# A change to a kernel

A Trainium2 kernel in Tile for eight cores. Each change is traced through the code before it is run; then its result is given, and at the end why.

## The inputs

From the reference program:

~~~python
kernel_name = 'mk_adaln_d1_jaxref_r8_c24b73'
~~~

The reference program's inputs, by name, type and shape, before any split over the cores:

~~~text
L0_attn_x: bfloat16 [4, 512, 256]
L0_attn_wq: bfloat16 [256, 256]
L0_attn_wk: bfloat16 [256, 256]
L0_attn_wv: bfloat16 [256, 256]
L0_attn_wo: bfloat16 [256, 256]
L0_ffn_gate_w: bfloat16 [32, 256]
L0_ffn_gate_up_proj: bfloat16 [32, 192, 256]
L0_ffn_down_proj: bfloat16 [32, 256, 96]
L0_ffn_shared_gate_w: bfloat16 [512, 256]
L0_ffn_shared_up_w: bfloat16 [512, 256]
L0_ffn_shared_down_w: bfloat16 [256, 512]
L0_ffn_shared_expert_gate_w: bfloat16 [1, 256]
L0_c: bfloat16 [4, 256]
L0_wmod: bfloat16 [256, 1536]
~~~

## The kernel

This version passes the check below.

~~~python
import concourse.bass as bass
import concourse.tile as tile
from concourse import mybir
from concourse.masks import make_identity
AF = mybir.ActivationFunctionType
ALU = mybir.AluOpType
AX = mybir.AxisListType
ET = mybir.EngineType
BF = mybir.dt.bfloat16
F32 = mybir.dt.float32
I32 = mybir.dt.int32
HEADROOM = 80.0
MAX_SPREAD = 148.0
FLAG_BITS = 0x3F7D70A4
EARLY = 3
GROUPS = [list(range(8))]
SIDES = ("left", "right")
def input_shard_spec():
    allc = ("core_a", "core_b", "hbm")
    return {
        "L0_attn_x": (("core_a", "core_b"), None, None),
        "L0_c": (("core_a", "core_b"), None),
        "L0_ffn_gate_up_proj": (allc, None, None),
        "L0_ffn_down_proj": (allc, None, None),
        "L0_ffn_shared_gate_w": (allc, None),
        "L0_ffn_shared_up_w": (allc, None),
        "L0_ffn_shared_down_w": (None, allc),
    }
def kernel(tc, ins, outs):
    nc = tc.nc
    x = ins["L0_attn_x"]
    wq, wk, wv, wo = (ins["L0_attn_w" + s] for s in "qkvo")
    gw = ins["L0_ffn_gate_w"]
    gu = ins["L0_ffn_gate_up_proj"]
    dn = ins["L0_ffn_down_proj"]
    sgw, suw, sdw = ins["L0_ffn_shared_gate_w"], ins["L0_ffn_shared_up_w"], ins["L0_ffn_shared_down_w"]
    segw = ins["L0_ffn_shared_expert_gate_w"]
    cin, wmod = ins["L0_c"], ins["L0_wmod"]
    out = outs[0]
    import contextlib
    with contextlib.ExitStack() as st:
        man = contextlib.ExitStack()
        man.enter_context(tc.manual_schedule(engines={ET.PE, ET.Activation, ET.DVE, ET.Pool}))
        cp = st.enter_context(tc.tile_pool(name="const", bufs=1))
        wp = st.enter_context(tc.tile_pool(name="work", bufs=2))
        pa = st.enter_context(tc.tile_pool(name="pacc", bufs=2, space=bass.MemoryType.PSUM))
        pt = st.enter_context(tc.tile_pool(name="ptp", bufs=2, space=bass.MemoryType.PSUM))
        pbx = [contextlib.ExitStack() for _ in range(2)]
        pbs = [pbx[i].enter_context(tc.tile_pool(name=f"pbig{i}", bufs=1, space=bass.MemoryType.PSUM, side=SIDES[i])) for i in range(2)]
        pms = [None, None]
        def to_moe(i):
            pbx[i].close()
            pms[i] = st.enter_context(tc.tile_pool(name=f"pmoe{i}", bufs=2, space=bass.MemoryType.PSUM, side=SIDES[i]))
        def big(i):
            return pbs[i % 2].tile([128, 1024], F32, name="big", tag="big")
        def acc():
            return pa.tile([128, 512], F32, name="acc", tag="acc")
        def tp(shape, dt):
            return pt.tile(shape, dt, name="tp", tag="tp")
        x_sb = cp.tile([128, 4, 256], BF, name="x_sb")
        xv = x[0].rearrange("(t p) d -> p t d", p=128)
        nc.sync.dma_start(out=x_sb[:, 0:2], in_=xv[:, 0:2])
        nc.scalar.dma_start(out=x_sb[:, 2:4], in_=xv[:, 2:4])
        w_sb = {nm: cp.tile([128, 2, 256], BF, name="w_sb_" + nm) for nm in "kqvo"}
        def wload(eng, nm, w):
            eng.dma_start(out=w_sb[nm][:], in_=w.rearrange("(b p) i -> p b i", p=128))
        cT = cp.tile([128, 2], BF, name="cT")
        nc.scalar.dma_start(out=cT[:], in_=cin[0].rearrange("(k p) -> p k", p=128))
        wload(nc.sync, "k", wk)
        wload(nc.scalar, "q", wq)
        wm = cp.tile([128, 2, 1536], BF, name="wm")
        wmv = wmod.rearrange("(k p) j -> p k j", p=128)
        gu_sb = cp.tile([128, 6, 256], BF, name="gu_sb")
        nc.sync.dma_start(out=wm[:, :, 0:512], in_=wmv[:, :, 0:512])
        nc.sync.dma_start(out=gu_sb[:], in_=gu.rearrange("e n d -> (e n) d").rearrange("(j p) d -> p j d", p=128))
        wload(nc.sync, "v", wv)
        dn_sb = cp.tile([128, 4, 2, 96], BF, name="dn_sb")
        nc.sync.dma_start(out=dn_sb[:].rearrange("p e b f -> p (e b) f"),
                          in_=dn.rearrange("e n d -> (e n) d").rearrange("(j p) d -> p j d", p=128))
        nc.sync.dma_start(out=wm[:, :, 512:1536], in_=wmv[:, :, 512:1536])
        sh_sb = cp.tile([128, 256], BF, name="sh_sb")
        nc.sync.dma_start(out=sh_sb[0:64], in_=sgw[:, :])
        nc.sync.dma_start(out=sh_sb[64:128], in_=suw[:, :])
        sd_sb = cp.tile([128, 2, 64], BF, name="sd_sb")
        nc.sync.dma_start(out=sd_sb[:], in_=sdw.rearrange("(b p) f -> p b f", p=128))
        gw_sb = cp.tile([33, 256], BF, name="gw_sb")
        nc.sync.dma_start(out=gw_sb[0:32], in_=gw[:, :])
        nc.sync.dma_start(out=gw_sb[32:33], in_=segw[:, :])
        wload(nc.sync, "o", wo)
        pid_sp = nc.sync.partition_id()
        own_sp = pid_sp % 2
        x_own = cp.tile([128, 2, 256], BF, name="x_own")
        nc.sync.dma_start(out=x_own[:], in_=x[0, bass.ds(own_sp * 256, 256), :].rearrange("(t p) d -> p t d", p=128))
        own_pe = nc.tensor.partition_id() % 2
        own_off = own_pe * 256
        wz = cp.tile([128, 512], BF, name="wz")
        ws = cp.tile([128, 1], F32, name="ws")
        wqT = cp.tile([128, 2, 16, 32], BF, name="wqT")
        wkT = cp.tile([128, 2, 16, 32], BF, name="wkT")
        identf = cp.tile([128, 128], F32, name="identf")
        ident = cp.tile([128, 128], BF, name="ident")
        mhalf = cp.tile([128, 4], F32, name="mhalf")
        ones16 = cp.tile([128, 1], F32, name="ones16")
        head = cp.tile([128, 1], F32, name="head")
        hmask = cp.tile([128, 4, 32], BF, name="hmask")
        bones = cp.tile([128, 80], F32, name="bones")
        bo4 = cp.tile([128, 4], F32, name="bo4")
        vaug = cp.tile([128, 4, 16, 17], BF, name="vaug")
        sel = cp.tile([128, 9, 128], BF, name="sel")
        modB = cp.tile([128, 6], F32, name="modB")
        gb = cp.tile([128, 256], F32, name="gb")
        gbr = cp.tile([128, 256], F32, name="gbr")
        gbm = cp.tile([128, 256], F32, name="gbm")
        gbn = cp.tile([128, 256], F32, name="gbn")
        screp = cp.tile([128, 2, 128], BF, name="screp")
        woT = cp.tile([128, 2, 256], BF, name="woT")
        gwf = cp.tile([128, 256], BF, name="gwf")
        cbs = [cp.tile([128, 128], BF, name=f"cb{t}") for t in range(2)]
        sdd = cp.tile([128, 2, 2, 64], BF, name="sdd")
        gwT = cp.tile([128, 2, 33], BF, name="gwT")
        gs_sb = cp.tile([128, 4, 4, 128], BF, name="gs_sb")
        ds_sb = cp.tile([128, 4, 256], BF, name="ds_sb")
        mv = cp.tile([128, 4, 2], F32, name="mv")
        h_tok = cp.tile([128, 4, 256], BF, name="h_tok")
        rstd = cp.tile([128, 4], F32, name="rstd")
        vcp, acp, gcp = nc.vector.tensor_copy, nc.scalar.copy, nc.gpsimd.tensor_copy
        def warm(n, cols=512):
            p = pt.tile([128, 512], F32, name="tp", tag="tp")
            for _ in range(n):
                nc.tensor.matmul(p[:, 0:cols], wz[:, 0:128], wz[:, 0:cols], start=True, stop=True)
        nc.vector.memset(wz[:], 0.0)
        nc.scalar.activation(ws[:], wz[:, 0:1], AF.Tanh)
        make_identity(nc, identf[:])
        nc.gpsimd.memset(mhalf[:], -0.5)
        nc.gpsimd.memset(bones[:], 0.0)
        nc.gpsimd.memset(hmask[:], 0.0)
        warm(6)
        nc.vector.memset(wkT[:], 0.0)
        nc.vector.memset(wqT[:], 0.0)
        qM = cp.tile([128, 2, 4, 4, 128], BF, name="qM")
        nc.gpsimd.memset(qM[:, 0, 2:4], 0.0)
        nc.gpsimd.memset(qM[:, 1], 0.0)
        bst = [cp.tile([128, 6], F32, name=f"bst{i}") for i in range(4)]
        def bn(i):
            nc.vector.bn_stats(bst[i][:], x_sb[:, i, :])
        def aggr(i):
            nc.vector.bn_aggr(mv[:, i, :], bst[i][:])
        def rs(i):
            nc.vector.tensor_scalar(rstd[:, i:i + 2], mv[:, i:i + 2, 1], 1e-5, None, op0=ALU.add)
            nc.gpsimd.tensor_tensor(rstd[:, i:i + 2], rstd[:, i:i + 2], mhalf[:, 0:2], op=ALU.pow)
        def norm(i):
            nc.vector.tensor_scalar(h_tok[:, i, :], x_sb[:, i, :], mv[:, i, 0:1], rstd[:, i:i + 1],
                                    op0=ALU.subtract, op1=ALU.mult)
        def wtr(nm, alloc=None):
            p = (alloc or tp)([128, 2, 256], BF)
            for k in range(2):
                for b in range(2):
                    nc.tensor.transpose(p[:, k, b * 128:(b + 1) * 128], w_sb[nm][:, b, k * 128:(k + 1) * 128], ident[:])
            return p
        def wev(p, dst, padded, engs):
            for k in range(2):
                if padded:
                    engs[k](dst[:, k, :, 0:16], p[:, k, :].rearrange("p (h d) -> p h d", d=16))
                else:
                    engs[k](dst[:, k, :], p[:, k, :])
        vcp(ident[:], identf[:])
        bn(0)
        bn(1)
        aggr(0)
        bn(2)
        aggr(1)
        rs(0)
        bn(3)
        aggr(2)
        aggr(3)
        rs(2)
        nc.vector.tensor_reduce(ones16[:], identf[:, 16:128:32], axis=AX.X, op=ALU.add)
        nc.vector.tensor_reduce(bo4[:], identf[:].rearrange("p (g r) -> p g r", g=4)[:, :, 0:16], axis=AX.X, op=ALU.add)
        nc.vector.tensor_scalar(head[:], ones16[:], HEADROOM, None, op0=ALU.mult)
        hc = cp.tile([128, 2], F32, name="hc")
        nc.vector.tensor_scalar(hc[:], cT[:], 0.5, None, op0=ALU.mult)
        thc = cp.tile([128, 2], F32, name="thc")
        nc.scalar.activation(thc[:], cT[:], AF.Tanh, scale=0.5)
        norm(0)
        norm(1)
        sc = cp.tile([128, 2], BF, name="sc")
        nc.vector.scalar_tensor_tensor(sc[:], thc[:], 1.0, hc[:], op0=ALU.add, op1=ALU.mult)
        wev(wtr("k"), wkT, True, (acp, acp))
        wev(wtr("q"), wqT, True, (acp, acp))
        norm(2)
        norm(3)
        modA = cp.tile([128, 4], F32, name="modA")
        pmA = tp([128, 4], F32)
        for q in range(2):
            for b in range(2):
                for k in range(2):
                    nc.tensor.matmul(pmA[:, 2 * q + b:2 * q + b + 1], wm[:, k, q * 256 + b * 128:q * 256 + b * 128 + 128],
                                     sc[:, k:k + 1], start=k == 0, stop=k == 1)
        vcp(modA[:, 0:2], pmA[:, 0:2])
        nc.vector.tensor_scalar(modA[:, 2:4], pmA[:, 2:4], 1.0, None, op0=ALU.add)
        vcp(hmask[:, :, 16], bo4[:])
        vcp(bones[:].rearrange("p (b r) -> p b r", r=20)[:, :, 0:4], bo4[:].unsqueeze(1).to_broadcast([128, 4, 4]))
        mine = [cp.tile([128, 3, 2, 128], BF, name=f"mine{k}") for k in range(2)]
        mine_d = cp.tile([128, 768], BF, name="mine_d")
        mine_s = cp.tile([128, 512], BF, name="mine_s")
        every = [cp.tile([128, 8, 768], BF, name=f"every{k}") for k in range(2)]
        every_d = cp.tile([128, 8, 768], BF, name="every_d")
        every_s = cp.tile([128, 8, 512], BF, name="every_s")
        def gutr(k):
            p = tp([128, 768], BF)[:] if k else pa.tile([128, 1024], BF, name="acc", tag="acc")[:, 0:768]
            for j in range(6):
                nc.tensor.transpose(p[:, j * 128:(j + 1) * 128], gu_sb[:, j, k * 128:(k + 1) * 128], ident[:])
            return p.rearrange("p (e g f c) -> p g f e c", e=4, g=2, f=3)
        def guev(p, k, g, cpy):
            cpy(mine[k][:, :, g, :].rearrange("p f (e c) -> p f e c", e=4), p[:, g])
        def spread(f, dst, src):
            with tc.collective(replica_groups=GROUPS, shared_outs=[dst[:]], sems=1, stream="w%d" % f) as cc:
                (recv,) = cc.sems
                inc = cc.remote_dma_broadcast_einops(dst[:], src, remote_sem=recv, repeat="R p f -> S p R f")
                cc.wait_inc(recv, inc, acquire=[dst[:]])
        hT = cp.tile([128, 2, 512], BF, name="hT")
        hb = [pbs[i].tile([128, 2048], BF, name="big", tag="big") for i in range(2)]
        hp = [hb[k][:, 0:512] for k in range(2)]
        def htr(i):
            for k in range(2):
                nc.tensor.transpose(hp[k][:, i * 128:(i + 1) * 128], h_tok[:, i, k * 128:(k + 1) * 128], ident[:])
        wvT = cp.tile([128, 2, 256], BF, name="wvT")
        dcp = cp.tile([128, 2, 3, 4, 32], BF, name="dcp")
        for i in range(4):
            htr(i)
        nc.vector.tensor_scalar(hT[:, 0, :], hp[0], modA[:, 2:3], modA[:, 0:1], op0=ALU.mult, op1=ALU.add)
        nc.scalar.activation(hT[:, 1, :], hp[1], AF.Identity, scale=modA[:, 3:4], bias=modA[:, 1:2])
        hold = {}
        pmS = cp.tile([128, 6], F32, name="pmS")
        def mod_a(qi):
            misc, q = hold["misc"], (3, 4, 2)[qi]
            for b in range(2):
                for k in range(2):
                    nc.tensor.matmul(misc[:, 2 * qi + b:2 * qi + b + 1], wm[:, k, q * 256 + b * 128:q * 256 + b * 128 + 128],
                                     sc[:, k:k + 1], start=k == 0, stop=k == 1)
        def mod_ev():
            vcp(pmS[:], hold["misc"][:, 0:6])
        def gwt_pe():
            for k in range(2):
                nc.tensor.matmul(hold["misc"][:, 64 + 33 * k:97 + 33 * k], gwf[:, k * 128:(k + 1) * 128], ident[:, 0:33], start=True, stop=True)
        def gwt_dve():
            vcp(gwT[:].rearrange("p k e -> p (k e)"), hold["misc"][:, 64:130])
        def gb_pe():
            p = hold["gb"] = acc()[:, 0:256]
            for k in range(2):
                nc.tensor.matmul(p, screp[:, k, :], wm[:, k, 1280:1536], start=k == 0, stop=k == 1)
        def gb_act():
            acp(gbr[:], hold["gb"])
        def mod_dve():
            sg = cp.tile([128, 2], F32, name="sga")
            mg = cp.tile([128, 2], F32, name="mga")
            src = pmS[:, 4:6]
            nc.vector.tensor_scalar(sg[:], src, 0.0, 2.0, op0=ALU.is_ge, op1=ALU.mult)
            nc.vector.tensor_scalar(mg[:], src, 0.25, None, op0=ALU.max)
            vcp(modB[:, 0:2], pmS[:, 0:2])
            nc.vector.scalar_tensor_tensor(mg[:], src, -1.0, mg[:], op0=ALU.mult, op1=ALU.max)
            nc.vector.tensor_scalar(modB[:, 2:4], pmS[:, 2:4], 1.0, None, op0=ALU.add)
            nc.vector.scalar_tensor_tensor(modB[:, 4:6], sg[:], -1.0, mg[:], op0=ALU.add, op1=ALU.mult)
            for b in range(2):
                nc.vector.tensor_scalar(w_sb["o"][:, b, :], w_sb["o"][:, b, :], modB[:, 4 + b:5 + b], None, op0=ALU.mult)
        nc.gpsimd.memset(vaug[:, :, :, 16:17], 1.0)
        kT = cp.tile([128, 4, 512], BF, name="kT")
        qT = cp.tile([128, 4, 256], BF, name="qT")
        kab = cp.tile([128, 4], F32, name="kab")
        ksum = cp.tile([128, 4], F32, name="ksum")
        qab = cp.tile([128, 4, 256], BF, name="qab")
        ubd = cp.tile([128, 4, 128], BF, name="ubd")
        def kproj(b, p):
            for k in range(2):
                nc.tensor.matmul(p, wkT[:, k, 4 * b:4 * b + 4, :].rearrange("p h d -> p (h d)"), hT[:, k, :], start=k == 0, stop=k == 1)
        def kevac(b, p, on_act):
            if on_act:
                nc.scalar.activation(kT[:, b, :], p, AF.Identity, bias=ones16[:], accum_out=ksum[:, b:b + 1])
            else:
                nc.vector.tensor_scalar(kT[:, b, :], p, ones16[:], 0.0, op0=ALU.add, op1=ALU.add, accum_out=ksum[:, b:b + 1])
        def kmax_r(b, eng=nc.vector):
            eng.tensor_reduce(kab[:, b:b + 1], kT[:, b, :], axis=AX.X, op=ALU.max, apply_absolute_value=True)
        def kmax_p(b, p):
            nc.vector.tensor_reduce(kab[:, b:b + 1], p, axis=AX.X, op=ALU.max, apply_absolute_value=True)
        def kmax_u(b):
            nc.vector.tensor_scalar(ubd[:, b, :], hmask[:].rearrange("p g r -> p (g r)"), kab[:, b:b + 1], -1.0, op0=ALU.mult, op1=ALU.mult)
        def kmax(b):
            kmax_r(b)
            kmax_u(b)
        pq = {}
        def qproj(b, slot):
            for k in range(2):
                nc.tensor.matmul(pq[b], wqT[:, k, 4 * b:4 * b + 4, :].rearrange("p h d -> p (h d)"),
                                 hT[:, k, bass.ds(own_off, 256)], start=slot == 0 and k == 0, stop=k == 1, skip_group_check=True)
        def qabs(b, src, n=1):
            nc.scalar.activation(qab[:, b:b + n, :].rearrange("p b q -> p (b q)"), src, AF.Abs)
        def bound(b):
            nc.tensor.matmul(pq[b], ubd[:, b, :], qab[:, b, :], start=False, stop=True, skip_group_check=True)
        def vproj(i2):
            p = tp([128, 2, 256], F32)
            for j in range(2):
                i = 2 * i2 + j
                for k in range(2):
                    nc.tensor.matmul(p[:, j, :], hT[:, k, i * 128:(i + 1) * 128], wvT[:, k, :], start=k == 0, stop=k == 1)
            return p
        def vevac(i2, p, cpy):
            cpy(vaug[:, 2 * i2:2 * i2 + 2, :, 0:16], p[:].rearrange("p t (h d) -> p t h d", d=16))
        units = [(t, b, gp) for t in range(2) for b in range(4) for gp in range(2)]
        sbuf = {}
        pv = {}
        def masked(u):
            return u >= 4
        def qmask(t, b, cpy=gcp, gs=range(4)):
            for g in gs:
                cpy(qM[32 * g:32 * g + 32, t, b, g, :], qT[32 * g:32 * g + 32, b, t * 128:(t + 1) * 128])
        def scores(u, s):
            t, b, gp = units[u]
            for kt in range(4):
                if masked(u):
                    nc.tensor.matmul(s[:, kt * 256:(kt + 1) * 256], kT[:, b, kt * 128:(kt + 1) * 128],
                                     qM[:, t, b, 2 * gp:2 * gp + 2, :].rearrange("p g q -> p (g q)"), start=True, stop=True)
                    continue
                for j in range(2):
                    g = 2 * gp + j
                    nc.tensor.matmul(s[:, j * 512 + kt * 128:j * 512 + (kt + 1) * 128],
                                     kT[32 * g:32 * g + 32, b, kt * 128:(kt + 1) * 128],
                                     qT[32 * g:32 * g + 32, b, t * 128:(t + 1) * 128], start=True, stop=True)
        def weigh(u, s, pr):
            nc.scalar.activation(pr[:], s[:], AF.Exp)
        def values(u, pr):
            t, b, gp = units[u]
            for j in range(2):
                h = 4 * b + 2 * gp + j
                for kt in range(4):
                    o = kt * 256 + j * 128 if masked(u) else j * 512 + kt * 128
                    nc.tensor.matmul(pv[t][:, h * 17:h * 17 + 17], pr[:, o:o + 128], vaug[:, kt, h, :], start=kt == 0, stop=kt == 3)
        prs = {}
        def expo(u):
            prs[u] = wp.tile([128, 1024], BF, name="pr", bufs=10)
            weigh(u, sbuf[u], prs[u])
        def snext(u, busy=0):
            sbuf[u] = big(u)
            if busy:
                nc.tensor.matmul(sbuf[u][:, 0:busy], wz[:, 0:128], wz[:, 0:busy], start=True, stop=True)
            scores(u, sbuf[u])
        def dum(t):
            if t not in pv:
                pv[t] = acc()
            for _ in range(2):
                nc.tensor.matmul(pv[t][:, 272:512], wz[:, 0:128], wz[:, 0:240], start=True, stop=True)
        def val(u):
            if units[u][0] not in pv:
                pv[units[u][0]] = acc()
            values(u, prs[u])
        def unit(u):
            expo(u)
            if u + 2 < len(units):
                snext(u + 2)
            val(u)
        def qevac(b, on_act=False):
            if on_act:
                nc.scalar.activation(qT[:, b, :], pq[b], AF.Identity, bias=head[:])
            else:
                nc.vector.tensor_scalar(qT[:, b, :], pq[b], head[:], None, op0=ALU.add)
        bonesv = bones[:, 0:64].rearrange("p (b h) -> p b h", h=16)
        kbd = cp.tile([128, 4, 128], BF, name="kbd")
        kmean = cp.tile([128, 4], F32, name="kmean")
        nmx = cp.tile([128, 1], F32, name="nmx")
        bnd = cp.tile([1, 1], F32, name="bnd")
        def check_a(part):
            if part == 0:
                nc.vector.tensor_scalar(kmean[:], ksum[:], 0.0, None, op0=ALU.max)
                nc.vector.scalar_tensor_tensor(kmean[:], ksum[:], -1.0, kmean[:], op0=ALU.mult, op1=ALU.max)
            else:
                nc.vector.scalar_tensor_tensor(kmean[:], kmean[:], 1.0 / 512.0, kab[:], op0=ALU.mult, op1=ALU.add)
                nc.vector.scalar_tensor_tensor(kbd[:, :, 0:16], bonesv, 1.0 / MAX_SPREAD, kmean[:].unsqueeze(2).to_broadcast([128, 4, 16]), op0=ALU.mult, op1=ALU.mult)
        def check_b():
            pc = hold["misc"]
            for b in range(4):
                nc.tensor.matmul(pc[:, 256:512], kbd[:, b], qab[:, b, :], start=b == 0, stop=b == 3)
        def check_m():
            nc.vector.tensor_reduce(nmx[:], hold["misc"][:, 256:512], axis=AX.X, op=ALU.max)
        def check_c():
            nc.tensor.matmul(hold["misc"][:, 16:32], nmx[:].to_broadcast([128, 128]), identf[:, 0:16], start=True, stop=True)
        def check_d():
            nc.vector.tensor_reduce(bnd[:], hold["misc"][0:1, 16:32], axis=AX.X, op=ALU.max)
        def rest_a_pe():
            pd = hold["pd"] = tp([128, 768], BF)
            for f in range(3):
                for b in range(2):
                    nc.tensor.transpose(pd[:, f * 256 + b * 128:f * 256 + (b + 1) * 128], dcp[:, b, f].rearrange("p e c -> p (e c)"), ident[:])
        def rest_a_dve():
            vcp(mine_d[:], hold["pd"][:])
        def rest_b_pe():
            ps = hold["ps"] = tp([128, 512], BF)
            for k in range(2):
                nc.tensor.transpose(ps[:, k * 128:(k + 1) * 128], sh_sb[:, k * 128:(k + 1) * 128], ident[:])
            for b in range(2):
                nc.tensor.transpose(ps[:, 256 + b * 128:256 + (b + 1) * 128], sdd[:, b].rearrange("p a f -> p (a f)"), ident[:])
        def rest_b_dve():
            vcp(mine_s[:], hold["ps"][:])
        def wo_pe():
            hold["wo"] = wtr("o")
        def wo_dve():
            wev(hold["wo"], woT, False, (vcp, vcp))
        def gate_b():
            nc.gpsimd.tensor_scalar(gbn[:], gbr[:], 0.0, -0.5, op0=ALU.is_ge, op1=ALU.add)
            nc.gpsimd.tensor_tensor(gbm[:], gbr[:], gbn[:], op=ALU.mult)
            nc.gpsimd.tensor_scalar(gbm[:], gbm[:], 0.125, 4.0, op0=ALU.max, op1=ALU.mult)
        def gate_c():
            nc.gpsimd.tensor_tensor(gb[:], gbm[:], gbn[:], op=ALU.mult)
        ds_g = cp.tile([128, 4, 256], BF, name="ds_g")
        def gated(gi):
            f, half = gi // 2, gi % 2
            w = every_d[:, half * 4:half * 4 + 4, f * 256:f * 256 + 256] if gi < 6 else ds_sb[:]
            nc.gpsimd.tensor_tensor(w if gi < 6 else ds_g[:], w, gb[:].unsqueeze(1).to_broadcast([128, 4, 256]), op=ALU.mult)
        for b in range(2):
            gcp(dcp[:, b], dn_sb[:, :, b, :].rearrange("p e (f c) -> p f e c", f=3))
        nc.gpsimd.memset(gwf[:], 0.0)
        nc.gpsimd.memset(sel[:], 0.0)
        gcp(gwf[0:33], gw_sb[:])
        for a in range(2):
            gcp(sdd[:, :, a, :], sd_sb[:])
        for t in range(2):
            nc.gpsimd.memset(cbs[t][:], 0.0)
        nc.gpsimd.memset(kbd[:], 0.0)
        gcp(screp[:], sc[:].unsqueeze(2).to_broadcast([128, 2, 128]))
        def kp(b):
            pk = tp([128, 512], F32)
            kproj(b, pk[:])
            return pk
        gp0 = gutr(0)
        pk0 = kp(0)
        q0 = acc()
        pq[0] = q0[:, 0:256]
        qproj(0, 0)
        for g in range(2):
            guev(gp0, 0, g, vcp)
        spread(0, every[0], mine[0][:].rearrange("p f g c -> p (f g c)"))
        kmax_p(0, pk0[:])
        qabs(0, pq[0])
        kmax_u(0)
        kevac(0, pk0[:], True)
        pk1 = kp(1)
        kmax_p(1, pk1[:])
        q1 = acc()
        pq[1] = q1[:, 0:256]
        qproj(1, 0)
        bound(0)
        pk2 = kp(2)
        qevac(0)
        kmax_u(1)
        qabs(1, pq[1])
        kevac(1, pk1[:], True)
        snext(0)
        snext(1)
        bound(1)
        pwv = wtr("v")
        q2 = acc()
        pq[2], pq[3] = q2[:, 0:256], q2[:, 256:512]
        qproj(2, 0)
        qproj(3, 1)
        kevac(2, pk2[:], False)
        expo(0)
        qevac(1)
        kmax_r(2)
        kmax_u(2)
        wev(pwv, wvT, False, (vcp, vcp))
        qabs(2, q2[:], 2)
        pk3 = kp(3)
        snext(2)
        bound(2)
        pv0_ = vproj(0)
        qevac(2)
        qmask(0, 2)
        qmask(1, 0)
        kevac(3, pk3[:], False)
        kmax_r(3)
        kmax_u(3)
        check_a(0)
        check_a(1)
        expo(1)
        snext(3)
        expo(2)
        vevac(0, pv0_, acp)
        pv1_ = vproj(1)
        hold["misc"] = acc()
        snext(4)
        bound(3)
        qevac(3)
        qmask(0, 3, vcp, (0, 1))
        qmask(0, 3, gcp, (2, 3))
        for b in range(1, 4):
            qmask(1, b)
        for qi in range(3):
            mod_a(qi)
        gwt_pe()
        expo(3)
        snext(5)
        check_b()
        check_m()
        expo(4)
        snext(6)
        gp1 = gutr(1)
        check_c()
        vevac(1, pv1_, vcp)
        check_d()
        expo(5)
        for g in range(2):
            guev(gp1, 1, g, vcp)
        spread(3, every[1], mine[1][:].rearrange("p f g c -> p (f g c)"))
        snext(7)
        expo(6)
        for u in range(1):
            val(u)
        fl = nc.values_load(bnd[0:1, 0:1].bitcast(I32), engines=[ET.PE, ET.DVE, ET.Activation], skip_runtime_bounds_check_because="bits of a float >= 0, only compared")
        for u in range(1, EARLY):
            val(u)
        nmz = cp.tile([128, 2, 4, 4, 32], BF, name="nmz")
        keep = cp.tile([128, 1], F32, name="keep")
        with tc.If(fl > FLAG_BITS), nc.allow_low_precision(reason="the row max may be rounded to bf16"):
            nc.vector.memset(nmz[:], 0.0)
            nc.vector.tensor_scalar(keep[:], ones16[:], -1.0, 1.0, op0=ALU.mult, op1=ALU.add)
            for t in range(2):
                for b in range(4):
                    for g in range(4):
                        s = sbuf[6 + g // 2][:, 512 * (g % 2):512 * (g % 2) + 512]
                        nc.tensor.matmul(s, qT[32 * g:32 * g + 16, b, t * 128:(t + 1) * 128], kT[32 * g:32 * g + 16, b, :], start=True, stop=True)
                        nc.vector.tensor_reduce(nmz[:, t, b, g, 16:17], s, axis=AX.X, op=ALU.max, negate=True)
            for t in range(2):
                for b in range(4):
                    s = sbuf[6 + b % 2][:, 0:128]
                    nc.tensor.matmul(s, nmz[:, t, b].rearrange("p g r -> p (g r)"), ident[:], start=True, stop=True)
                    nc.vector.scalar_tensor_tensor(qT[:, b, t * 128:(t + 1) * 128], qT[:, b, t * 128:(t + 1) * 128], keep[:], s,
                                                   op0=ALU.mult, op1=ALU.add)
            for t in range(2):
                for b in range(4):
                    if t or b > 1:
                        qmask(t, b, vcp)
            for u in range(7):
                scores(u, sbuf[6 + u % 2])
                weigh(u, sbuf[6 + u % 2], prs[u])
            for u in range(EARLY):
                values(u, prs[u])
            scores(7, sbuf[7])
        gcp(sel[0:32, 0:8].rearrange("p r (e f) -> p (r e) f", f=32), ident[0:32, 0:32].unsqueeze(2).to_broadcast([32, 32, 32]))
        nc.gpsimd.memset(sel[32:33, 8], 1.0)
        esv = every_s[:].rearrange("p (s a) f -> p s a f", a=2)
        def relayout():
            for a in range(2):
                gcp(gs_sb[:, :, :, 64 * a:64 * a + 64], esv[:, :, a, 0:256].rearrange("p s (c f) -> p s c f", f=64))
            for a in range(2):
                gcp(ds_sb[64 * a:64 * a + 64], esv[64 * a:64 * a + 64, :, a, 256:512])
        x1 = [cp.tile([128, 256], F32, name=f"x1_{t}") for t in range(2)]
        state = [{}, {}]
        def wtile(t, shape, dt, nm):
            state[t][nm] = wp.tile(shape, dt, name=nm)
            return state[t][nm]
        def pvv(t):
            return pv[t][:, 0:272].rearrange("p (h d) -> p h d", d=17)
        def dve0r(t):
            rz = wtile(t, [128, 16, 1], F32, "rz")
            nc.vector.reciprocal(rz[:], pvv(t)[:, :, 16:17])
        def dve0m(t):
            at = wtile(t, [128, 16, 16], BF, "at")
            nc.vector.tensor_tensor(at[:], pvv(t)[:, :, 0:16], state[t]["rz"][:].to_broadcast([128, 16, 16]), op=ALU.mult)
        def dve0(t):
            dve0r(t)
            dve0m(t)
        def pe0(t):
            p = state[t]["p"] = pa.tile([128, 2, 128], BF, name="acc", tag="acc") if t else tp([128, 2, 128], BF)
            for k in range(2):
                nc.tensor.transpose(p[:, k, :], state[t]["at"][:].rearrange("p h d -> p (h d)")[:, k * 128:(k + 1) * 128], ident[:])
        def dve1(t):
            vcp(wtile(t, [128, 2, 128], BF, "atT")[:], state[t]["p"][:])
        def pe1(t):
            p = state[t]["p"] = tp([128, 256], F32)
            for k in range(2):
                nc.tensor.matmul(p[:], state[t]["atT"][:, k, :], woT[:, k, :], start=k == 0, stop=k == 1)
        def dve2(t):
            nc.vector.tensor_tensor(x1[t][:], state[t]["p"][:], x_own[:, t, :], op=ALU.add)
            b6 = wtile(t, [128, 6], F32, "b6")
            mv2 = wtile(t, [128, 2], F32, "mv2")
            nc.vector.bn_stats(b6[:], x1[t][:])
            nc.vector.bn_aggr(mv2[:], b6[:])
            rs2 = wtile(t, [128, 1], F32, "rs2")
            nc.vector.tensor_scalar(rs2[:], mv2[:, 1:2], 1e-5, None, op0=ALU.add)
            nc.gpsimd.tensor_tensor(rs2[:], rs2[:], mhalf[:, 0:1], op=ALU.pow)
        def dve3(t):
            h2 = wtile(t, [128, 256], F32, "h2")
            nc.vector.tensor_scalar(h2[:], x1[t][:], state[t]["mv2"][:, 0:1], state[t]["rs2"][:], op0=ALU.subtract, op1=ALU.mult)
        def pe3(t):
            p = state[t]["p"] = tp([128, 2, 128], F32)
            for k in range(2):
                nc.tensor.transpose(p[:, k, :], state[t]["h2"][:, k * 128:(k + 1) * 128], identf[:])
        def dve4(t):
            p = state[t]["p"]
            h2T = wtile(t, [128, 2, 128], BF, "h2T")
            h2L = wtile(t, [128, 2, 128], BF, "h2L")
            h2Tf = wtile(t, [128, 2, 128], F32, "h2Tf")
            for k in range(2):
                if t:
                    nc.scalar.activation(h2Tf[:, k, :], p[:, k, :], AF.Identity, scale=modB[:, 2 + k:3 + k], bias=modB[:, k:k + 1])
                else:
                    nc.vector.tensor_scalar(h2Tf[:, k, :], p[:, k, :], modB[:, 2 + k:3 + k], modB[:, k:k + 1], op0=ALU.mult, op1=ALU.add)
            (acp if t else vcp)(h2T[:], h2Tf[:])
        def dve4l(t):
            nc.vector.tensor_tensor(state[t]["h2L"][:], state[t]["h2Tf"][:], state[t]["h2T"][:], op=ALU.subtract)
        def pe4h(t):
            pl = state[t]["p5"] = tp([128, 33], F32)
            for k in range(2):
                nc.tensor.matmul(pl[:], state[t]["h2T"][:, k, :], gwT[:, k, :], start=k == 0, stop=False)
        def pe4l(t):
            for k in range(2):
                nc.tensor.matmul(state[t]["p5"][:], state[t]["h2L"][:, k, :], gwT[:, k, :], start=False, stop=k == 1)
        def pe4(t):
            pe4h(t)
            pe4l(t)
        def dve5a(t):
            pl = state[t]["p5"]
            m8 = wtile(t, [128, 8], F32, "m8")
            nc.vector.max(m8[:], pl[:, 0:32])
            nm = wtile(t, [128, 1], F32, "nm")
            nc.vector.tensor_scalar(nm[:], m8[:, 0:1], -0.5 if t else -1.0, None, op0=ALU.mult)
        def soft(t, part):
            st_ = state[t]
            pl, m8, nm = st_["p5"], st_["m8"], st_["nm"]
            if part == 0:
                ex = wtile(t, [128, 32], F32, "ex")
                z = wtile(t, [128, 1], F32, "z")
                tg = wtile(t, [128, 1], F32, "tg")
                if t:
                    nc.scalar.activation(ex[:], pl[:, 0:32], AF.Tanh, scale=0.5, bias=nm[:])
                else:
                    nc.scalar.activation(ex[:], pl[:, 0:32], AF.Exp, bias=nm[:], accum_out=z[:])
                nc.scalar.activation(tg[:], pl[:, 32:33], AF.Tanh, scale=0.5)
                if t:
                    dn1 = wtile(t, [128, 32], F32, "dn1")
                    nc.vector.tensor_scalar(dn1[:], ex[:], -1.0, 1.0, op0=ALU.mult, op1=ALU.add)
            elif part == 1 and t:
                nc.vector.reciprocal(st_["dn1"][:], st_["dn1"][:])
            elif part == 2 and t:
                nc.vector.scalar_tensor_tensor(st_["ex"][:], st_["ex"][:], 1.0, st_["dn1"][:], op0=ALU.add, op1=ALU.mult, accum_out=st_["z"][:])
            elif part == 3:
                em = wtile(t, [128, 32], F32, "em")
                s4 = wtile(t, [128, 1], F32, "s4")
                nc.vector.scalar_tensor_tensor(em[:], pl[:, 0:32], m8[:, 3:4], st_["ex"][:], op0=ALU.is_ge, op1=ALU.mult, accum_out=s4[:])
                cb = state[t]["cb"] = cbs[t]
                nc.vector.tensor_scalar(cb[:, 32:33], st_["tg"][:], 1.0, 0.5, op0=ALU.add, op1=ALU.mult)
            elif part == 4:
                den = wtile(t, [128, 1], F32, "den")
                nc.vector.tensor_scalar(den[:], st_["z"][:], 1e-20, st_["s4"][:], op0=ALU.mult, op1=ALU.add)
            elif part == 5:
                nc.vector.reciprocal(st_["den"][:], st_["den"][:])
            elif part == 6:
                nc.vector.tensor_scalar(st_["cb"][:, 0:32], st_["em"][:], st_["den"][:], None, op0=ALU.mult)
        def dve5b(t):
            for part in range(7):
                soft(t, part)
        def pe5(t):
            p = state[t]["p"] = tp([128, 128], BF)
            nc.tensor.transpose(p[:], state[t]["cb"][:], ident[:])
        def dve6(t):
            vcp(wtile(t, [128, 128], BF, "cbT")[:], state[t]["p"][:])
        def w_pe(t, c):
            if "wt" not in state[t]:
                wtile(t, [128, 9, 128], BF, "wt")
            r0, n = 4 * c, (4, 4, 1)[c]
            p = state[t]["wp", c] = tp([128, n, 128], F32)
            for r in range(n):
                nc.tensor.matmul(p[:, r, :], sel[:, r0 + r, :], state[t]["cbT"][:], start=True, stop=True)
        def w_ev(t, c):
            r0, n = 4 * c, (4, 4, 1)[c]
            acp(state[t]["wt"][:, r0:r0 + n, :], state[t]["wp", c][:])
        gus, hhs = {}, {}
        y = {}
        def gate_up(t, gi, gs=(0, 1)):
            f, half = gi // 2, gi % 2
            h2T = state[t]["h2T"]
            for g in gs:
                s = gus[t, gi, g] = pms[G.index((t, gi)) % 2].tile([128, 512], F32, name="gu", tag="gu")
                for r4 in range(4):
                    for k in range(2):
                        if gi < 6:
                            lw = every[k][:, half * 4 + r4, f * 256 + g * 128:f * 256 + (g + 1) * 128]
                        else:
                            lw = gs_sb[:, r4, 2 * k + g, :]
                        nc.tensor.matmul(s[:, r4 * 128:(r4 + 1) * 128], lw, h2T[:, k, :], start=k == 0, stop=k == 1)
        aas, bbs = {}, {}
        def silu(t, gi):
            aas[t, gi] = wp.tile([128, 512], BF, name="aa", bufs=3)
            nc.scalar.activation(aas[t, gi][:], gus[t, gi, 0][:], AF.Silu)
        def glu_b(t, gi):
            bbs[t, gi] = wp.tile([128, 512], BF, name="bb", bufs=3)
            nc.vector.tensor_tensor(bbs[t, gi][:], aas[t, gi][:], gus[t, gi, 1][:], op=ALU.mult)
        def glu_h(t, gi):
            half = gi % 2
            wt = state[t]["wt"]
            hh = wp.tile([128, 4, 128], BF, name="hh", bufs=3)
            wsl = wt[:, half * 4:half * 4 + 4, :] if gi < 6 else wt[:, 8:9, :].to_broadcast([128, 4, 128])
            nc.vector.tensor_tensor(hh[:], bbs[t, gi][:].rearrange("p (r q) -> p r q", r=4), wsl, op=ALU.mult)
            hhs[t, gi] = hh
        def glu_aw(t, gi):
            aw = aas[t, gi, 1] = wp.tile([128, 4, 128], BF, name="aw", bufs=1)
            nc.vector.tensor_tensor(aw[:], aas[t, gi][:].rearrange("p (r q) -> p r q", r=4),
                                    state[t]["wt"][:, 8:9, :].to_broadcast([128, 4, 128]), op=ALU.mult)
        def glu_hw(t, gi):
            aw = aas[t, gi, 1]
            hh = hhs[t, gi] = wp.tile([128, 4, 128], BF, name="hh", bufs=3)
            for r in range(2):
                nc.vector.tensor_tensor(hh[:, 2 * r:2 * r + 2, :], aw[:, 2 * r:2 * r + 2, :],
                                        gus[t, gi, 1][:, 256 * r:256 * r + 256].rearrange("p (r q) -> p r q", r=2), op=ALU.mult)
        def down(t, gi):
            f, half = gi // 2, gi % 2
            def rw(r4, lo, hi):
                return every_d[:, half * 4 + r4, f * 256 + lo:f * 256 + hi] if gi < 6 else (ds_g if t else ds_sb)[:, r4, lo:hi]
            if t and gi > 2:
                if gi == 3:
                    y["h"] = [acc(), tp([128, 512], F32)]
                for c in range(2):
                    for r4 in range(4):
                        nc.tensor.matmul(y["h"][c][:, 0:128], hhs[t, gi][:, r4, :], rw(r4, c * 128, c * 128 + 128),
                                         start=(gi == 3 and r4 == 0), stop=(gi == 6 and r4 == 3))
                return
            if t not in y:
                y[t] = acc()
            for r4 in range(4):
                nc.tensor.matmul(y[t][:, 0:256], hhs[t, gi][:, r4, :], rw(r4, 0, 256),
                                 start=(gi == 0 and r4 == 0), stop=(gi == (2 if t else 6) and r4 == 3))
        outv = out.rearrange("b s d -> (b s) d").rearrange("(r a p) d -> a p r d", r=8, a=2, p=128)
        def accum(t):
            yo = wp.tile([128, 256], F32, name="yo")
            nc.vector.tensor_tensor(yo[:], y[t][:, 0:256], gb[:], op=ALU.mult)
            return yo
        def share(om, oe, parts):
            n = 128 // parts
            sl = [slice(c * n, c * n + n) for c in range(parts)]
            with tc.collective(replica_groups=GROUPS, shared_outs=[oe[v] for v in sl], sems=parts, stream="o%d" % parts) as cc:
                incs = [cc.remote_dma_broadcast_einops(oe[v], om[v], remote_sem=r, repeat="R p f -> S p R f")
                        for v, r in zip(sl, cc.sems)]
                for v, r, inc in zip(sl, cc.sems, incs):
                    cc.wait_inc(r, inc, acquire=[oe[v]])
        om = [cp.tile([128, 256], BF, name=f"om{t}") for t in range(2)]
        oe = [cp.tile([128, 8, 256], BF, name=f"oe{t}") for t in range(2)]
        def finish0():
            nc.gpsimd.tensor_tensor(om[0][:], accum(0)[:], x1[0][:], op=ALU.add)
            share(om[0], oe[0], 1)
            for r0, r1 in ((0, 3), (3, 6), (6, 8)):
                nc.sync.dma_start(out=outv[0][:, r0:r1], in_=oe[0][:, r0:r1])
        def partial():
            nc.gpsimd.tensor_tensor(x1[1][:], accum(1)[:], x1[1][:], op=ALU.add)
        def finish1():
            cs = [slice(c * 128, c * 128 + 128) for c in range(2)]
            for c in range(2):
                nc.vector.tensor_tensor(om[1][:, cs[c]], y["h"][c][:, 0:128], x1[1][:, cs[c]], op=ALU.add)
            share(om[1], oe[1], 4)
            for c in range(4):
                (nc.sync, nc.scalar)[c % 2].dma_start(out=outv[1][32 * c:32 * c + 32], in_=oe[1][32 * c:32 * c + 32])
        def run(t, *fs):
            for f in fs:
                f(t)
        snext(8)
        expo(7)
        mod_ev()
        gwt_dve()
        mod_dve()
        for u in range(EARLY, 6):
            val(u)
        snext(9)
        expo(8)
        val(6)
        val(7)
        wo_pe()
        snext(10)
        expo(9)
        dve0(0)
        wo_dve()
        run(0, pe0, dve1)
        snext(11)
        expo(10)
        run(0, pe1)
        run(0, dve2)
        val(8)
        snext(12)
        expo(11)
        val(9)
        rest_a_pe()
        rest_a_dve()
        spread(1, every_d, mine_d[:])
        run(0, dve3)
        snext(13)
        expo(12)
        val(10)
        snext(14)
        expo(13)
        run(0, pe3, dve4, dve4l)
        val(11)
        snext(15)
        expo(14)
        G = [(t, g) for t in range(2) for g in range(7)]
        to_moe(0)
        val(12)
        val(13)
        expo(15)
        to_moe(1)
        val(14)
        gate_up(0, 0, (0,))
        run(0, pe4, dve5a)
        dve5b(0)
        gate_up(0, 0, (1,))
        gate_up(0, 1)
        gb_pe()
        val(15)
        silu(0, 0)
        silu(0, 1)
        run(1, dve0r)
        run(0, pe5, dve6)
        rest_b_pe()
        w_pe(0, 0)
        w_ev(0, 0)
        gb_act()
        glu_b(0, 0)
        rest_b_dve()
        spread(2, every_s, mine_s[:])
        gate_b()
        gate_up(0, 2)
        silu(0, 2)
        w_pe(0, 1)
        w_ev(0, 1)
        run(1, dve0m)
        run(1, pe0)
        glu_h(0, 0)
        N = len(G)
        for i, (t, g) in enumerate(G):
            nx = G[i + 2] if i + 2 < N else None
            if i == 0:
                gate_up(0, 3, (0,))
                down(t, g)
            elif i == 1:
                gate_up(0, 3, (1,))
            elif i == 6:
                gate_up(*nx)
                down(t, g)
                run(1, pe5, dve6)
                gate_up(*G[i + 3], (0,))
            elif i == 7:
                gate_up(*nx, (1,))
                gate_up(*G[i + 3], (0,))
            elif i == 8:
                gate_up(*nx, (1,))
            elif i == 4:
                gate_up(*nx)
                run(1, pe4)
            elif i == N - 3:
                gate_up(*nx, (1,))
            elif nx:
                gate_up(*nx)
            if nx and i != N - 3 and i:
                silu(*nx)
            if i == 0:
                w_pe(0, 2)
                w_ev(0, 2)
            if i == N - 4:
                gate_up(*G[N - 1], (0,))
                silu(*G[N - 1])
            if i + 1 == N - 1:
                glu_aw(*G[i + 1])
                glu_hw(*G[i + 1])
            elif i + 1 < N:
                if i != 1:
                    glu_b(*G[i + 1])
                if i == 0:
                    run(1, dve1, pe1)
                if i == 3:
                    run(1, dve4l)
                if i == 4:
                    run(1, dve5a)
                if i == 5:
                    soft(1, 3)
                    soft(1, 4)
                if i == N - 4:
                    partial()
                if i == 6:
                    w_pe(1, 0)
                    w_ev(1, 0)
                glu_h(*G[i + 1])
            if i == 1:
                run(1, dve3)
            if i == 4:
                for part in range(3):
                    soft(1, part)
            if i == 7:
                finish0()
            if i == 5:
                soft(1, 5)
                soft(1, 6)
            if i == 0:
                glu_b(0, 2)
                run(1, dve2)
            if i != 6 and i:
                down(t, g)
            if i == 2:
                run(1, pe3, dve4)
            if i in (3, 4, 5):
                gated(i)
            if i == 8:
                gated(6)
            if i == 1:
                relayout()
                gate_c()
            if i == 6 or i == 8:
                w_pe(1, i // 2 - 2)
                w_ev(1, i // 2 - 2)
            if i == N - 1:
                finish1()
        man.close()
~~~

## The check

Each version is built for the chip and then run in the instruction-level simulator with its race detector on. The run must end, and the outputs must be finite and agree with the reference within bounds. A version can fail by a data race, a semaphore race, a deadlock, NaN or inf, wrong values, a read of memory that it has not written, or a refusal by the build. The simulator fills memory that was never written with NaN and refuses most reads of bytes that still belong to an earlier tile. Tile gives a tile its slot at its first write; tiles of one tag take their slots in the order in which the code first writes them, while other ready work may be reordered; a deadlock over slots is found when the kernel is built.

## Change 1, to the kernel above

~~~diff
--- before.py
+++ after.py
@@ -502,6 +502,7 @@
         expo(4)
         snext(6)
         gp1 = gutr(1)
+        val(0)
         check_c()
         vevac(1, pv1_, vcp)
         check_d()
@@ -511,7 +512,7 @@
         spread(3, every[1], mine[1][:].rearrange("p f g c -> p (f g c)"))
         snext(7)
         expo(6)
-        for u in range(1):
+        for u in range(1, 1):
             val(u)
         fl = nc.values_load(bnd[0:1, 0:1].bitcast(I32), engines=[ET.PE, ET.DVE, ET.Activation], skip_runtime_bounds_check_because="bits of a float >= 0, only compared")
         for u in range(1, EARLY):
~~~

### Trace

1. Hunk one adds `val(0)` after `gp1 = gutr(1)` and before `check_c()`; it touches PSUM tag "acc" (`pv[0]`), `prs[0]` and `vaug`. Hunk two turns `for u in range(1)` into `for u in range(1, 1)`, so the later call of `val(0)` disappears. No shape, semaphore or pool size is altered.

2. Hunk two first. `range(1, 1)` yields nothing, and the next loop `range(1, EARLY)` still runs u = 1 and 2. Unit 0 is therefore computed exactly once on the normal path, at the new place. The count of values calls is unchanged.

3. Does the earlier `acc()` upset the two slots of tag "acc"? First writes in order: `gp0` from `gutr(0)`, `q0`, `q1`, `q2`, `hold["misc"]`, then `pv[0]`. That order is the same before and after the change. `pv[0]` is sixth and needs the slot of the fourth, `q2`, while `misc` stays alive in the other. The last users of `q2` are `bound(3)` on PE and `qevac(3)` on DVE, both written well before the new line. `qevac(3)` waits on `bound(3)`, which waits on `kmax_u(3)` and `qabs(2, q2[:], 2)`, none of which waits on the new matmuls. The slot comes free, so no cycle arises here.

4. Is the "tp" tag involved? `pv1_` and `gp1` hold its two slots around this point; `gp1` takes the slot freed by `vevac(0, pv0_, acp)`, an earlier ACT instruction. `val(0)` takes no "tp" tile. Closed.

5. Could PE stall for ever at the new line? `values(0, prs[0])` needs the exponentials of `expo(0)`, written far earlier on ACT. `check_c()` behind it needs `nmx` from `check_m()`, already ahead on DVE. `vevac(1, pv1_, vcp)` would now have to follow the matmuls that read `vaug`, but those matmuls do not depend on it. No deadlock.

6. Now the operands of the moved matmuls. `units[0]` is (0, 0, 0), so h = 0 for j = 0 and h = 1 for j = 1. For each, kt runs 0 to 3 with `pr[:, o:o + 128]` and `vaug[:, kt, h, :]`. With `masked(0)` false, o = 0, 128, 256, 384 for j = 0 and 512 to 896 for j = 1; `expo(0)` wrote all 1024 columns. That operand is complete.

7. Who writes `vaug[:, kt, 0:2, :]` before this read? `nc.gpsimd.memset(vaug[:, :, :, 16:17], 1.0)` fills only column 16. `vevac(0, pv0_, acp)` writes `vaug[:, 0:2, :, 0:16]`, and it stands before the new line. The other half, `vaug[:, 2:4, :, 0:16]`, is written only by `vevac(1, pv1_, vcp)`.

8. Where is that line relative to the read? The changed order is `gp1 = gutr(1)`, `val(0)`, `check_c()`, `vevac(1, pv1_, vcp)`, `check_d()`. So for kt = 2 and kt = 3 the read comes before the only write in program order. Dependencies follow the order of the code, so the read gets no wait on the later evacuation; the evacuation instead waits for the read. In the unchanged order `val(0)` followed `expo(6)`, after `vevac(1)`.

9. Could those bytes have been written some other way? `vaug` is a distinct name in the bufs=1 pool "const", with no full memset. For kt = 2, h = 0, columns 0 to 15 hold never-written SBUF, which the simulator fills with NaN. All four kt matmuls accumulate into `pv[0][:, 0:17]` and likewise 17:34, so sixteen columns of each head would be poisoned. Only the `tc.If(fl > FLAG_BITS)` branch recomputes `values(0)`, and that is the rare path; in any case the bad read would already have happened.

10. Weighing: slot order, deadlock and duplication all close. The read of `vaug[:, 2:4, 0:2, 0:16]` ahead of its writer is certain on every schedule, since the code order itself places it first. NaN in `pv[0]` and the attention output would be its consequence, so the forecast is a read of unwritten memory, with NaN as the neighbouring label.

Verdict before the run: it reads memory that it has not written, or goes out of bounds (chance of passing: 2 in 100).

### Result

The version read memory that it had not written, or went out of bounds.

~~~text
concourse.bass_interp.WorkerFailure: Worker process crashed during simulation: 1 (exit code 1), 2 (exit code 1), 4 (exit code 1), 5 (exit code 1), 6 (exit code 1)
Worker 1 raised RuntimeError: Attempt to read data for sbuf tensor vaug_160 (id: 31) accessed memory that's partially uninitialized
(The other workers' errors are in this exception's `raised`, and on stderr.)
~~~

## Trying a fix

Steps 7 to 9 found this fault: the uninitialized part of `vaug_160`, reported by worker 1, is `vaug[:, 2:4, 0:2, 0:16]`, read by `val(0)`. A repair must put `vevac(1, pv1_, vcp)` before that read; doing so keeps `val(0)` ahead of `check_c()`.

~~~diff
--- before.py
+++ after.py
@@ -503,7 +503,7 @@
         snext(6)
         gp1 = gutr(1)
+        vevac(1, pv1_, vcp)
         val(0)
         check_c()
-        vevac(1, pv1_, vcp)
         check_d()
         expo(5)
~~~

All of `vaug` is now written before `val(0)` reads it. PE keeps the order `gutr(1)`, `val(0)`, `check_c()`, and DVE keeps `check_m()`, the evacuation, `check_d()`. The new wait of PE on DVE could close a cycle, but `vevac(1, pv1_, vcp)` needs only `vproj(1)`, which PE issued earlier, and `check_m()` needs only `check_b()`. Slot order in "acc" and "tp" is unchanged, so a second hidden fault is unlikely. Chance of passing: 95 in 100.

The patched version passed the check.

The check confirms that `vaug` is written before `val(0)` reads it and that slots and waits still close; the patched version was not run on a chip. It is a cure and keeps `val(0)` ahead of `check_c()`. PE now gives up issuing those matmuls before the evacuation on DVE is done. Placing `val(0)` between `vevac(1, pv1_, vcp)` and `check_d()` would also mend it, with `check_c()` first.

## Why change 1 failed

The rule comes from the code and the language: dependencies are tracked in the order in which accesses are written, so a read gets no wait on a write that the code places later. In the original kernel `val(0)` stood after `expo(6)`, behind the evacuation.

A chip would be harmed: PE would multiply whatever stale SBUF bytes lie there into `pv[0]` (not run).

The trace in hindsight. The forecast was right. Steps 7 and 8 decided it.

Step 9 is sound as a conditional in "All four kt matmuls accumulate into `pv[0][:, 0:17]` and likewise 17:34, so sixteen columns of each head would be poisoned", though the failing run stopped at a read of `vaug`. Its count of sixteen columns per head is right, as is its statement that `vaug` has no full memset.

The slot order of step 3 recounts correctly: gp0, q0, q1, q2, misc, then `pv[0]`. The patched version has the same slot order, and its pass of the check agrees with step 3. It does not test the wait of `vevac(1, pv1_, vcp)` on the matmuls that step 5 weighs, because there the evacuation comes first; step 5 rests on the code.

To carry over. When a consumer call is moved earlier in a kernel whose dependencies follow code order, list every slice it reads, loop index by loop index, and find each slice's writer ahead of the new place. A tile filled by several partial evacuations needs all of them counted.
